# A change to a kernel

A Trainium2 kernel in raw Bass. Each change is traced through the code before it is run; then its result is given, and at the end why.

## The inputs

The reference program's inputs, by name, type and shape:

~~~text
x: float32 [32, 64, 128]
ctx_1024: float32 [32, 1601, 128]
mask_BxSxS2_bf1: bool [32, 64, 1601]
L0_xattn_Wq: float32 [128, 128]
L0_xattn_bq: float32 [128]
L0_xattn_Wk: float32 [128, 128]
L0_xattn_bk: float32 [128]
L0_xattn_Wv: float32 [128, 128]
L0_xattn_bv: float32 [128]
L0_xattn_Wo: float32 [128, 128]
L0_xattn_bo: float32 [128]
L0_attn_Wq: float32 [128, 128]
L0_attn_bq: float32 [128]
L0_attn_Wk: float32 [2, 128, 128]
L0_attn_bk: float32 [2, 128]
L0_attn_Wv: float32 [2, 128, 128]
L0_attn_bv: float32 [2, 128]
L0_attn_Wo: float32 [128, 128]
L0_attn_bo: float32 [128]
L0_attn_ln_g: float32 [128]
L0_attn_ln_b: float32 [128]
L0_ffn_gate_w: float32 [8, 128]
L0_ffn_expert_bias: float32 [8]
L0_ffn_w_up: float32 [8, 512, 128]
L0_ffn_w_down: float32 [8, 128, 512]
~~~

## The kernel

This version passes the check below. Parts that the changes do not touch are left out, as marked.

~~~python
from contextlib import ExitStack
import concourse.bass as bass
from concourse import mybir
F32 = mybir.dt.float32
BF16 = mybir.dt.bfloat16
U8 = mybir.dt.uint8
U16 = mybir.dt.uint16
I32 = mybir.dt.int32
ALU = mybir.AluOpType
ACT = mybir.ActivationFunctionType
AX = mybir.AxisListType
P = 128
NB, SQ, SK, D = 32, 64, 1601, 128
NH = 16
DH = D // NH
NPAIR = NH // 2
TOK = NB * SQ
NT = TOK // P
# ... lines 19 to 24 left out
M_SLICE = slice(49, 85, 7)
# ... lines 26 to 37 left out
E, I = 8, 512
# ... lines 39 to 44 left out
LATE_WEIGHTS = [
    ("x_bv", [P, 1], False), ("x_wo", [P, D], False), ("x_bo", [P, D], True),
    ("w5", [P, 5 * D], False), ("b5", [P, 5 * D], True), ("blocks", [P, D], False),
    ("ln_g", [P, 1], False), ("ln_b", [P, 1], False), ("a_wo", [P, D], False), ("a_bo", [P, D], True),
# ... lines 49 to 52 left out
class QueryPhase:
    def __init__(self, nc, ctx, drams, keep, room):
        self.nc, self.d, self.keep, self.room = nc, drams, keep, room
        sb = lambda n, s, d: ctx.enter_context(nc.sbuf_tensor(n, s, d))
        sem = lambda n: ctx.enter_context(nc.semaphore(n))
        self.wq, self.bq, self.bqs = sb("wq", [P, D], F32), sb("bq", [P, 1], F32), sb("bqs", [P, 1], F32)
        self.stats, self.mv = sb("stats", [P, NT, 6], F32), sb("mv", [P, NT, 2], F32)
        self.eps_t, self.expo, self.rstd = sb("eps_t", [P, NT], F32), sb("expo", [P, NT], F32), sb("rstd", [P, NT], F32)
# ... lines 61 to 70 left out
        self.fmin_done, self.fsum_done, self.ok_done, self.okm_done, self.flag_done, self.cst = (
            sem("fmin_done"), sem("fsum_done"), sem("ok_done"), sem("okm_done"), sem("flag_done"), sem("cst"))
# ... lines 73 to 77 left out
    def load_x(self, sp):
# ... lines 79 to 84 left out
        sp.dma_start(x_sb[:, 4:NT, :], xv[:, 4:NT, :]).then_inc(self.x_in[1], 16)
# ... lines 86 to 94 left out
    def gpsimd(self, pool, meanwhile):
        nc = self.nc
        pool.memset(self.keep["ones_f"][:, :], 1.0).then_inc(self.cst, 1)
        pool.memset(self.eps_t[:, :], EPS).then_inc(self.cst, 1)
        pool.memset(self.expo[:, :], -0.5).then_inc(self.cst, 1)
        pool.wait_ge(self.cst, 3)
        for n, (t0, t1) in enumerate(((0, 4), (4, NT))):
            meanwhile(n)
            pool.wait_ge(self.var_done, t1)
            nc.gpsimd.tensor_tensor(self.rstd[:, t0:t1], self.mv[:, t0:t1, 1], self.eps_t[:, t0:t1], ALU.add)\
                .then_inc(self.cst, 1)
            pool.wait_ge(self.cst, 4 + n)
            nc.gpsimd.tensor_tensor(self.rstd[:, t0:t1], self.rstd[:, t0:t1], self.expo[:, t0:t1], ALU.pow)\
                .then_inc(self.rstd_done, 1)
    def vector(self, dve):
        nc, x_sb, xn = self.nc, self.keep["x_sb"], self.room["xn"]
        for n, (t0, t1) in enumerate(((0, 4), (4, NT))):
# ... lines 112 to 118 left out
        nc.vector.tensor_scalar(self.bqs[:, :], self.bq[:, :], DH ** -0.5, None, ALU.mult).then_inc(self.bqs_done, 1)
        nc.vector.tensor_copy(self.keep["ident_b"][:, :], self.keep["ident"][:, :]).then_inc(self.identb_done, 1)
        for n, (t0, t1) in enumerate(((0, 4), (4, NT))):
            dve.wait_ge(self.rstd_done, n + 1)
            for t in range(t0, t1):
                nc.vector.tensor_scalar(xn[:, t * D:(t + 1) * D], x_sb[:, t, :], self.mv[:, t, 0:1],
                                        self.rstd[:, t:t + 1], ALU.subtract, ALU.mult).then_inc(self.xn_done, 1)
        qf, rest = self.room["qf"], self.rest
        for g in range(4):
            s = slice(512 * g, 512 * g + 512)
# ... lines 129 to 141 left out
    def check_mask(self, dve):
# ... lines 143 to 147 left out
        nc.vector.scalar_tensor_tensor(out=self.ok_b[:, :], in0=self.fsum[:, :], scalar=257.0 * self.piece,
                                       in1=self.ok_a[:, :], op0=ALU.is_equal, op1=ALU.mult).then_inc(self.ok_done, 1)
# ... lines 150 to 173 left out
    def tensor(self, pe, g):
# ... lines 175 to 180 left out
        for t in range(4 * g, 4 * g + 4):
            last = nc.tensor.transpose(ps_t[g % 2][:, (t % 4) * P:(t % 4 + 1) * P], xn[:, t * D:(t + 1) * D],
# ... lines 183 to 189 left out
    def count_true(self, pe):
        pe.wait_ge(self.ok_done, 3)
        pe.wait_ge(self.cst, 1)
# ... lines 193 to 202 left out
LOADS = {-47: "ctx", -28: "k_write", -26: "k_read", -5: "m_rows"}
# ... lines 204 to 224 left out
        if b is not None and (kind, b, n) not in PRIMED:
# ... lines 226 to 240 left out
def cross_attention(nc, keep, drams, w, late_in):
# ... lines 242 to 244 left out
    with ExitStack() as ctx:
        sb = lambda n, s, d: ctx.enter_context(nc.sbuf_tensor(n, s, d))
        psb = lambda n: ctx.enter_context(nc.psum_tensor(n, [P, 512], F32))
        sem = lambda n: ctx.enter_context(nc.semaphore(n))
        wk, wv, bk = sb("wk", [P, D], F32), sb("wv", [P, D], F32), sb("bk", [P, 1], F32)
# ... lines 250 to 279 left out
        score = ctx.enter_context(nc.psum_tensor("score", [P, 2, 512], F32))
        maxps = [ctx.enter_context(nc.psum_tensor(f"maxps{i}", [P, 2, 512], F32)) for i in range(2)]
        pvps, misc = psb("pvps"), psb("misc")
        query = QueryPhase(nc, ctx, drams, keep, {
# ... lines 284 to 290 left out
        cst, ones_in, xb_done = sem("cst1"), [sem(f"ones_in{i}") for i in range(NB3)], sem("xb_done")
# ... lines 292 to 294 left out
        v_done, v_evac = sem("v_done"), sem("v_evac")
# ... lines 296 to 328 left out
        def rows_of(j):
            return slice(ROW0 + j, ROW0 + j + 15 * ROW_STEP + 1, ROW_STEP)
# ... lines 331 to 335 left out
        def sync_program(sp):
# ... lines 337 to 384 left out
            with sp.If(query.all_true(sp)):
# ... lines 386 to 388 left out
                for pos in range(FIRST, LAST):
# ... lines 390 to 393 left out
                    for off, what in LOADS.items():
                        b = batch_at(pos, off)
                        if b is None or (b < 2 and what in ("k_write", "k_read")) or (what == "ctx" and b < NB3):
                            continue
                        if what == "ctx":
                            sp.wait_ge(v_done, (b - NB3 + 1) * 4)
# ... lines 400 to 410 left out
            with sp.Else():
                def body(b, r, half, known):
                    if known != 0:
                        sp.wait_ge(v_done, b * 4)
# ... lines 415 to 436 left out
        def pool_program(pool):
# ... lines 438 to 492 left out
            for t in range(NT):
                last = nc.gpsimd.tensor_tensor(keep["x_sb"][:, t, :], keep["x_sb"][:, t, :], w["x_bo"][:, :], ALU.add)
            last.then_inc(xb_done, 1)
            pool.wait_ge(xb_done, 1)
            for g in range(NE):
                pool.wait_ge(e_var, 4 * g + 4)
                mine = slice(4 * g, 4 * g + 4)
                nc.gpsimd.tensor_tensor(query.rstd[:, mine], query.mv[:, mine, 1], query.eps_t[:, mine], ALU.add)\
# ... lines 501 to 504 left out
        def scalar_program(act):
# ... lines 506 to 521 left out
            def early(kind, g):
                if kind == "att":
                    if g == 0:
                        act.wait_ge(late_in, LATE)
                        act.wait_ge(v_done, NB * 4)
# ... lines 527 to 589 left out
        def vector_program(dve):
# ... lines 591 to 595 left out
            def split_m(b, first):
# ... lines 597 to 605 left out
                nc.vector.tensor_scalar(at(0), heads(mx), -1.0, None, ALU.mult).then_inc(m_chain, 1)
                dve.wait_ge(m_chain, b * 4 + 2)
                nc.vector.scalar_tensor_tensor(out=heads(mrest), in0=heads(mx), scalar=-1.0, in1=at(0),
                                               op0=ALU.mult, op1=ALU.subtract).then_inc(m_chain, 1)
# ... lines 610 to 613 left out
            def evac_v(b, g, p, used):
                t0, t1 = VG[g]
                n = keys_of(t1 - 1)
                dve.wait_ge(v_done, b * 4 + (g + 1))
# ... lines 618 to 626 left out
            def norm_o(b, r, p):
# ... lines 628 to 631 left out
                for a in range(2):
                    dst = att[64 * p:64 * p + 64, bass.ds(r * D, D)].rearrange("q (p a d) -> q p a d", a=2, d=DH)
                    nc.vector.tensor_tensor(
                        dst[:, :, a, :], back[64 * a:64 * a + 64, :, a * DH:(a + 1) * DH],
                        rec[64 * a:64 * a + 64, :].unsqueeze(2).to_broadcast([64, NPAIR, DH]),
                        ALU.mult).then_inc(att_done, 1)
            def early(kind, g):
                if kind == "sum":
                    if g == 0:
                        dve.wait_ge(xb_done, 1)
                        dve.wait_ge(v_done, NB * 4)
                    dve.wait_ge(e_wo_ps, g + 1)
                    nc.vector.tensor_tensor(x_sb[:, 4 * g:4 * g + 4, :], e_wo_bank.rearrange("p (t d) -> p t d", d=D),
                                            x_sb[:, 4 * g:4 * g + 4, :], ALU.add).then_inc(e_sum, 1)
# ... lines 646 to 651 left out
                else:
                    dve.wait_ge(e_rstd, g + 1)
                    for t in e_tiles(g):
                        last = nc.vector.tensor_scalar(ctxT[1][:, t * P:(t + 1) * P], x_sb[:, t, :],
                                                       query.mv[:, t, 0:1], query.rstd[:, t:t + 1],
                                                       ALU.subtract, ALU.mult)
                    last.then_inc(e_xn, 1)
            nc.vector.memset(tiny[:, :], 1e-9).then_inc(cst, 1)
# ... lines 660 to 665 left out
            last.then_inc(cst, 1)
# ... lines 667 to 685 left out
            with dve.Else():
                def body(b, r, half, known):
# ... lines 688 to 708 left out
                    for t in range(KT):
                        n = keys_of(t)
                        for h in range(2):
                            at = lambda a: a[0:n, :].rearrange("k (h q) -> k h q", q=SQ)
                            hs = slice(h * 512, h * 512 + 512)
# ... lines 714 to 730 left out
        def tensor_program(pe):
# ... lines 732 to 737 left out
            def v_proj(b, g, buf):
# ... lines 739 to 743 left out
                last.then_inc(v_done, 1)
            def max_step(b, s, buf, queries, first):
# ... lines 746 to 751 left out
                for a in range(2):
                    rows = slice(64 * a, 64 * a + 64)
                    for side in range(2):
                        pair = 2 * quad + side
                        last = nc.tensor.matmul(maxps[s % 2][64 * side:64 * side + 64, a, 0:w], queries[rows, pair, :],
                                                kst[buf][rows, pair, lo:lo + w], start=True, stop=True)
# ... lines 758 to 764 left out
            def scores(b, t, buf, queries, into=score):
                n = keys_of(t)
                for pair in range(NPAIR):
                    for a in range(2):
                        rows = slice(64 * a, 64 * a + 64)
                        last = nc.tensor.matmul(into[0:n, a, pair * SQ:(pair + 1) * SQ],
                                                kst[buf][rows, pair, t * P:t * P + n], queries[rows, pair, :],
# ... lines 772 to 839 left out
            with pe.If(query.all_true(pe)):
# ... lines 841 to 870 left out
                def value_tile(tile):
                    if 0 <= tile < TILES:
                        b, t = divmod(tile, KT)
                        p_v(b, t, b % 2, tile % NPR, b == 0)
                pe.wait_ge(cst, 2)
                for pos in range(FIRST, LAST):
                    for tile in SCORES_AT.get(pos, (pos,)):
                        score_tile(tile)
                    for tile in values_at(pos):
                        value_tile(tile)
                    other(pos)
                    maxima(pos)
                    for kind, g in EARLY_PE.get(pos, ()):
                        early(kind, g)
            with pe.Else():
                def body(b, r, half, known):
                    prev = ("v", 0, 1) if known == 0 else ("o", b - 1, 0)
                    work = [("k", j) for j in range(NCH)] + [("v", g) for g in range(4)]
                    if known == 1:
                        pe.wait_ge(ctx_in[0], 32)
                    for kind, n in work[NCH + 2:] if known == 0 else work[NCH:] if known == 1 else work:
                        evacuated(pe, *prev)
                        if kind == "k":
                            k_proj(b, b, n, 0)
                        else:
                            v_proj(b, n, 0)
                        prev = (kind, b, n)
                    pe.wait_ge(cst, 2)
                    keys_in(pe, b)
                    pe.wait_ge(qe_in, b * 96 + 96)
                    pe.wait_ge(m_zeroed, b * 16 + 16)
                    if not isinstance(b, int):
                        pe.sem_inc(max_begun, 1)
                    for s in range(16):
                        max_step(b, s, 0, qe, known == 0)
                    evacuated(pe, *prev)
                    m_rows(b)
                    evacuated(pe, "m", b, 0)
                    for h in range(2):
                        if h:
                            pe.wait_ge(fill_evac, b * 2 + 1)
                        nc.tensor.matmul(misc[:, :], m_ones[:, h, :], mrows[:, :, :], start=True, stop=True)\
                            .then_inc(fill_done, 1)
                    pe.wait_ge(m_in, b * 16 + 16)
                    for t in range(KT):
                        if not (known == 0 and t == 0):
                            pe.wait_ge(exp_done, b * KT + t)
                        scores(b, t, 0, qe)
                        p_v(b, t, 0, t % 2, known == 0)
                    pe.wait_ge(fill_evac, b * 2 + 2)
                    o_back(b)
                pe.wait_ge(sel_done, 4)
                batches(pe, body)
                for pos in EARLY_PE:
                    for kind, g in EARLY_PE[pos]:
                        early(kind, g)
        block = ctx.enter_context(nc.Block())
        @block.sync
        def _(sp):
            sync_program(sp)
        @block.gpsimd
        def _(pool):
            pool_program(pool)
        @block.scalar
        def _(act):
            scalar_program(act)
        @block.vector
        def _(dve):
            vector_program(dve)
        @block.tensor
        def _(pe):
            tensor_program(pe)
def self_attention(nc, w, keep, load_expert):
    (x_sb, att, xnT, xn1, xn3T, logit, ident, late_in) = keep
    NG, GT = 4, 4
    QK, VV = 3 * D, 2 * D
    G8 = QK // DH
    with ExitStack() as ctx:
        sb = lambda n, s: ctx.enter_context(nc.sbuf_tensor(n, s, F32))
        psb = lambda n: ctx.enter_context(nc.psum_tensor(n, [P, 512], F32))
# ... lines 951 to 957 stand in the diff
        state = sb("state", [P, NT, 2 * D])
        qT = sb("qT", [P, TOK])
        on, onT = xn1, attT
        stats, mv = sb("stats1", [P, 3, NT, 6]), sb("mv1", [P, 3, NT, 2])
        rstd, epsv, minus_half = sb("rstd1", [P, 3, NT]), sb("epsv", [P, GT]), sb("minus_half", [P, GT])
# ... lines 963 to 970 stand in the diff
        stat_done, var_done, rstd_done = sem("stat1"), sem("var1"), sem("rstd1_done")
        eps_add = sem("eps_add")
        n_done, cst, x1b_done, wsum_done = sem("n_done"), sem("cst2"), sem("x1b_done"), sem("wsum_done")
        th_done, w_done, sq_done, ss_done, root_done, nrm_add, inv_done, k_ready = (
            sem("th_done"), sem("w_done"), sem("sq_done"), sem("ss_done"), sem("root_done"), sem("nrm_add"),
            sem("inv_done"), sem("k_ready"))
        g_done, st1, state_done = sem("g_done"), sem("st1"), sem("state_done")
        gate_done, logit_done = sem("gate_done"), sem("logit_done")
# ... lines 979 to 985 stand in the diff
        grp = lambda g: slice(GT * g, GT * g + GT)
        nth = lambda rnd, g: 0 if rnd == 0 else 1 + (rnd - 1) * NG + g
        T_Q, T_ON, T_X3 = 2, 2 + NG, 2 + 2 * NG
        @block.sync
        def _(sp):
            for p in range(2):
                load_expert(sp, p, p)
        @block.gpsimd
# ... lines 994 to 1002 stand in the diff
                    pool.wait_ge(var_done, (n + 1) * GT)
                    nc.gpsimd.tensor_tensor(rstd[:, rnd, grp(g)], mv[:, rnd, grp(g), 1], epsv[:, :], ALU.add)\
                        .then_inc(eps_add, 1)
                    pool.wait_ge(eps_add, n + 1)
                    nc.gpsimd.tensor_tensor(rstd[:, rnd, grp(g)], rstd[:, rnd, grp(g)], minus_half[:, :], ALU.pow)\
                        .then_inc(rstd_done, 1)
            rstds(0)
# ... lines 1010 to 1021 stand in the diff
                    last = nc.gpsimd.tensor_tensor(x_sb[:, t, :], x_sb[:, t, :], w["a_bo"][:, :], ALU.add)
                last.then_inc(x1b_done, 1)
            rstds(1)
            rstds(2)
        @block.scalar
        def _(act):
            act.wait_ge(late_in, LATE)
            def out_of_psT(n, dst, scale=None, bias=None):
                act.wait_ge(t_done, n + 1)
                if bias is None:
                    nc.scalar.activation(dst, psT[n % 2][:, :], ACT.Copy).then_inc(t_evac, 1)
                elif scale is None:
                    nc.scalar.activation(dst, psT[n % 2][:, :], ACT.Identity, bias=bias).then_inc(t_evac, 1)
                else:
                    nc.scalar.activation(dst, psT[n % 2][:, :], ACT.Identity, bias=bias, scale=scale).then_inc(t_evac, 1)
            part = lambda a, g: a[:, 512 * g:512 * g + 512]
            out_of_psT(0, part(attT, NG - 1), bias=w["x_bv"][:, 0:1])
            def square(g):
                act.wait_ge(w_done, g + 1)
                if g >= 2:
                    act.wait_ge(ss_done, g - 1)
                nc.scalar.activation(sq[:, g % 2, :, :], y[:, grp(g), :], ACT.Square, bias=1.0).then_inc(sq_done, 1)
            for g in range(NG):
# ... lines 1045 to 1051 stand in the diff
                if g:
                    square(g - 1)
                if g == 1:
                    out_of_psT(1, part(xnT, NG - 1))
            square(NG - 1)
            for g in range(NG):
                act.wait_ge(ss_done, g + 1)
                nc.scalar.activation(nrm[:, grp(g), :], ss[:, grp(g), :], ACT.Sqrt).then_inc(root_done, 1)
            for g in range(NG):
                out_of_psT(T_Q + g, part(qT, g))
            for g in range(NG):
                out_of_psT(T_ON + g, part(onT, g), scale=w["ln_g"][:, 0:1], bias=w["ln_b"][:, 0:1])
            for g in range(NG):
                out_of_psT(T_X3 + g, part(xn3T, g))
        @block.vector
        def _(dve):
            dve.wait_ge(late_in, LATE)
            for j in range(5):
                last = nc.vector.tensor_tensor(wsum[:, cols(j)], w["w5"][:, cols(j)], ident[:, :], ALU.add)
            last.then_inc(wsum_done, 1)
            def statistics(rnd, g, src):
                n = nth(rnd, g)
                for t in tiles(g):
                    nc.vector.bn_stats(stats[:, rnd, t, :], src(t)).then_inc(stat_done, 1)
                dve.wait_ge(stat_done, (n + 1) * GT)
                for t in tiles(g):
                    nc.vector.bn_aggr(mv[:, rnd, t, :], stats[:, rnd, t, :]).then_inc(var_done, 1)
            def normalise(rnd, g, src, dst):
                n = nth(rnd, g)
                dve.wait_ge(rstd_done, n + 1)
                for t in tiles(g):
                    last = nc.vector.tensor_scalar(dst[:, t, :], src(t), mv[:, rnd, t, 0:1], rstd[:, rnd, t:t + 1],
                                                   ALU.subtract, ALU.mult)
                last.then_inc(n_done, 1)
            dve.wait_ge(m_done, 1)
            nc.vector.tensor_tensor(x_sb[:, grp(NG - 1), :], psM[1][:, :].rearrange("p (t d) -> p t d", d=D),
                                    x_sb[:, grp(NG - 1), :], ALU.add).then_inc(m_evac, 1)
            dve.wait_ge(m_evac, 1)
            statistics(0, NG - 1, lambda t: x_sb[:, t, :])
            def biases(g):
                for t in tiles(g):
                    dve.wait_ge(p_done, t + 1)
                    nc.vector.tensor_tensor(y[:, t, :], q_of(t)[:, 0:QK], w["b5"][:, 0:QK], ALU.add).then_inc(y_done, 1)
            def silu(g):
                dve.wait_ge(th_done, g + 1)
                nc.vector.scalar_tensor_tensor(out=y[:, grp(g), :], in0=th[:, grp(g), :], scalar=1.0,
                                               in1=y[:, grp(g), :], op0=ALU.add, op1=ALU.mult).then_inc(w_done, 1)
            def sum_squares(g):
                dve.wait_ge(sq_done, g + 1)
                nc.vector.tensor_reduce(ss[:, grp(g), :].rearrange("p t h -> p (t h)"),
                                        sq[:, g % 2, :, :].rearrange("p t (h d) -> p (t h) d", d=DH), AX.X, ALU.add)\
                    .then_inc(ss_done, 1)
            for g in range(NG + 2):
                if g < NG:
                    biases(g)
                if g == 0:
                    normalise(0, NG - 1, lambda t: x_sb[:, t, :], xn1)
                if 1 <= g < NG + 1:
                    silu(g - 1)
                if g >= 2:
                    sum_squares(g - 2)
            for g in range(NG):
                dve.wait_ge(root_done, g + 1)
                flat = nrm[:, grp(g), :].rearrange("p t h -> p (t h)")
                nc.vector.tensor_scalar(flat, flat, 2e-6, None, ALU.add).then_inc(nrm_add, 1)
            def invert(g):
                dve.wait_ge(nrm_add, g + 1)
                flat = nrm[:, grp(g), :].rearrange("p t h -> p (t h)")
                nc.vector.reciprocal(flat, flat).then_inc(inv_done, 1)
            def by_norms(g):
                dve.wait_ge(inv_done, g + 1)
                heads = y[:, grp(g), :].rearrange("p t (h d) -> p (t h) d", d=DH)
                flat = nrm[:, grp(g), :].rearrange("p t h -> p (t h)")
                nc.vector.scalar_tensor_tensor(
                    out=heads, in0=heads, scalar=1.0, in1=flat.unsqueeze(2).to_broadcast([P, GT * G8, DH]),
# ... lines 1127 to 1141 stand in the diff
                if g + 1 < NG:
                    invert(g + 1)
                if g < NG:
                    by_norms(g)
                if g:
                    states(g - 1)
            for g in range(NG):
                dve.wait_ge(m_done, 1 + g + 1)
                statistics(1, g, lambda t: o_of(g)[:, cols(t % GT)])
                if g:
                    normalise(1, g - 1, lambda t: o_of(g - 1)[:, cols(t % GT)], on)
            normalise(1, NG - 1, lambda t: o_of(NG - 1)[:, cols(t % GT)], on)
            dve.wait_ge(t_done, T_X3)
            for g in range(NG):
                dve.wait_ge(m_done, 1 + NG + g + 1)
                dve.wait_ge(x1b_done, g + 1)
                nc.vector.tensor_tensor(x_sb[:, grp(g), :], psM[g % 2][:, :].rearrange("p (t d) -> p t d", d=D),
                                        x_sb[:, grp(g), :], ALU.add).then_inc(m_evac, 1)
                dve.wait_ge(m_evac, 1 + g + 1)
                statistics(2, g, lambda t: x_sb[:, t, :])
                if g:
                    normalise(2, g - 1, lambda t: x_sb[:, t, :], on)
            normalise(2, NG - 1, lambda t: x_sb[:, t, :], on)
            dve.wait_ge(gate_done, NG)
            nc.vector.tensor_tensor(
                logit[:, :, :], psQ[:, 0:NT * E].rearrange("p (t e) -> p t e", e=E),
                w["ebias"][:, :].unsqueeze(1).to_broadcast([P, NT, E]), ALU.add).then_inc(logit_done, 1)
            dve.wait_ge(logit_done, 1)
        @block.tensor
        def _(pe):
            pe.wait_ge(late_in, LATE)
            def into_psT(n, src, g):
                if n >= 2:
                    pe.wait_ge(t_evac, n - 1)
                for t in tiles(g):
                    last = nc.tensor.transpose(psT[n % 2][:, cols(t % GT)], src(t), ident[:, :])
                last.then_inc(t_done, 1)
            def into_psM(read_out, lhsT, rhs, g, ready):
                if g >= 2:
                    pe.wait_ge(m_evac, read_out + g - 1)
                pe.wait_ge(t_evac, ready)
                for t in tiles(g):
                    last = nc.tensor.matmul(psM[g % 2][:, cols(t % GT)], lhsT[:, cols(t)], rhs, start=True, stop=True)
                last.then_inc(m_done, 1)
            def project(t):
                if t >= 2:
                    pe.wait_ge(y_done, t - 1)
                nc.tensor.matmul(q_of(t)[:, 0:QK], xnT[:, cols(t)], wsum[:, 0:QK], start=True, stop=True)
                if t >= 2:
                    pe.wait_ge(v_copied, t - 1)
                nc.tensor.matmul(v_of(t)[:, 0:VV], xnT[:, cols(t)], wsum[:, QK:QK + VV], start=True, stop=True)\
                    .then_inc(p_done, 1)
            into_psT(0, lambda t: att[:, cols(t)], NG - 1)
            pe.wait_ge(wsum_done, 1)
            for t in range(2):
                project(t)
            pe.wait_ge(t_evac, 1)
            for t in tiles(NG - 1):
                last = nc.tensor.matmul(psM[1][:, cols(t % GT)], attT[:, cols(t)], w["x_wo"][:, :], start=True, stop=True)
            last.then_inc(m_done, 1)
            for t in range(2, 2 * GT):
                project(t)
            pe.wait_ge(n_done, 1)
            into_psT(1, lambda t: xn1[:, t, :], NG - 1)
            for t in range(2 * GT, NT):
                if t == 3 * GT:
                    pe.wait_ge(t_evac, 2)
                project(t)
            for g in range(NG):
# ... lines 1211 to 1222 stand in the diff
                pe.wait_ge(state_done, min(NT, GT * (g + 1) + 2))
                if g < 2:
                    pe.wait_ge(m_evac, 1)
                for t in tiles(g):
                    for b in range(2):
                        last = nc.tensor.matmul(o_of(g)[64 * b:64 * b + 64, cols(t % GT)],
                                                qT[:, t * P + 64 * b:t * P + 64 * b + 64], state[:, t, b * D:(b + 1) * D],
                                                start=True, stop=True)
                last.then_inc(m_done, 1)
            for g in range(NG):
                pe.wait_ge(n_done, 1 + g + 1)
                into_psT(T_ON + g, lambda t: on[:, t, :], g)
            for g in range(NG):
                into_psM(1, onT, w["a_wo"][:, :], g, T_ON + g + 1)
            def gate(g):
                pe.wait_ge(t_evac, T_X3 + g + 1)
                pe.wait_ge(state_done, NT)
                for t in tiles(g):
                    last = nc.tensor.matmul(psQ[:, t * E:(t + 1) * E], xn3T[:, cols(t)], w["gate"][:, :],
                                            start=True, stop=True)
                last.then_inc(gate_done, 1)
            for g in range(NG):
                pe.wait_ge(n_done, 1 + NG + g + 1)
                into_psT(T_X3 + g, lambda t: on[:, t, :], g)
                if g:
                    gate(g - 1)
            gate(NG - 1)
def experts(nc, keep, load_expert, out_d):
    (x_sb, xn3, xn3T, logit, before, wup, wdn, up_in) = keep
    TB = TOK // 512
    with ExitStack() as ctx:
        sb = lambda n, s: ctx.enter_context(nc.sbuf_tensor(n, s, F32))
        psb = lambda n: ctx.enter_context(nc.psum_tensor(n, [P, 512], F32))
        sem = lambda n: ctx.enter_context(nc.semaphore(n))
        hT = [sb(f"hT{i}", [P, IC, 512]) for i in range(2)]
        acc = sb("acc", [P, NT, D])
        ex, pr = sb("ex", [P, NT, E]), sb("pr", [P, NT, E])
        top, tot, rtot = sb("top", [P, NT]), sb("tot", [P, NT]), sb("rtot", [P, NT])
        above, ties, rank = sb("above", [P, NT, E, E]), sb("ties", [P, NT, E, E]), sb("rank", [P, NT, E])
        kept, tot2, sw = sb("kept", [P, NT, E]), sb("tot2", [P, NT]), sb("sw", [P, NT * E])
        swe = [sb(f"swe{i}", [P, NT]) for i in range(2)]
        stats, mv = sb("stats3", [P, NT, 6]), sb("mv3", [P, NT, 2])
        rstd, epsv, minus_half = sb("rstd3", [P, NT]), sb("epsv3", [P, 4]), sb("minus_half3", [P, 4])
        ps_up = [psb(f"ps_up{i}") for i in range(4)]
        ps_dn = [psb(f"ps_dn{i}") for i in range(2)]
        exp_done, chain, swe_done = sem("gexp_done"), sem("gate_chain"), sem("swe_done")
        up_done, gelu_done, dn_done, acc_done = sem("up_done"), sem("gelu_done"), sem("dn_done"), sem("acc_done")
        acc_zero, res_done = sem("acc_zero"), sem("res_done")
        sub_done, cst, eps_add, rstd_done = sem("sub_done"), sem("cst3"), sem("eps_add3"), sem("rstd3_done")
        stat_done, var_done, n_done, y_done, stored = sem("stat3"), sem("var3"), sem("n3"), sem("y3"), sem("stored")
        block = ctx.enter_context(nc.Block())
        def pairs(eng, body, last_apart=False):
            for p in range(2):
                body(p, 0, p, p)
            with eng.Fori(1, E // 2 - last_apart) as r:
                for p in range(2):
                    body(r * 2 + p, r, p, None)
            if last_apart:
                for p in range(2):
                    body(E - 2 + p, E // 2 - 1, p, E - 2 + p)
        @block.sync
        def _(sp):
            def body(e, r, p, known):
                if known is None:
                    sp.wait_ge(dn_done, e * TB - TB)
                    load_expert(sp, e, p)
            pairs(sp, body)
            out_v = out_d.rearrange("(t p) d -> p t d", p=P)
            for g in range(4):
                sp.wait_ge(y_done, g + 1)
                sp.dma_start(out_v[:, 4 * g:4 * g + 4, :], acc[:, 4 * g:4 * g + 4, :]).then_inc(stored, 16)
            sp.wait_ge(stored, 64)
        @block.scalar
        def _(act):
            act.wait_ge(sub_done, 1)
            nc.scalar.activation(ex[:, :, :], logit[:, :, :], ACT.Exp).then_inc(exp_done, 1)
            def body(e, r, p, known):
                for tb in range(TB):
                    for c in range(IC):
                        act.wait_ge(up_done, e * (TB * IC) + (tb * IC + c + 1))
# ... lines 1303 to 1307 left out
        def _(pool):
            nc.gpsimd.tensor_tensor(x_sb[:, :, :], x_sb[:, :, :], xn3[:, :, :], ALU.add).then_inc(res_done, 1)
            pool.memset(epsv[:, :], EPS).then_inc(cst, 1)
            pool.memset(minus_half[:, :], -0.5).then_inc(cst, 1)
            pool.wait_ge(cst, 2)
            for g in range(4):
                pool.wait_ge(var_done, 4 * (g + 1))
                s = slice(4 * g, 4 * g + 4)
                nc.gpsimd.tensor_tensor(rstd[:, s], mv[:, s, 1], epsv[:, :], ALU.add).then_inc(eps_add, 1)
# ... lines 1317 to 1319 left out
        def _(dve):
# ... lines 1321 to 1325 left out
            by_e = lambda a: a[:, :].unsqueeze(2).to_broadcast([P, NT, E])
# ... lines 1327 to 1330 left out
            then_wait(nc.vector.tensor_reduce(tot[:, :], ex[:, :, :], AX.X, ALU.add))
            then_wait(nc.vector.reciprocal(rtot[:, :], tot[:, :]))
            then_wait(nc.vector.tensor_tensor(pr[:, :, :], ex[:, :, :], by_e(rtot), ALU.mult))
            of_j = pr[:, :, :].unsqueeze(2).to_broadcast([P, NT, E, E])
            of_e = pr[:, :, :].unsqueeze(3).to_broadcast([P, NT, E, E])
            nc.vector.tensor_tensor(above[:, :, :, :], of_j, of_e, ALU.is_gt)
            then_wait(nc.vector.tensor_tensor(ties[:, :, :, :], of_j, of_e, ALU.is_equal))
            then_wait(nc.vector.tensor_tensor(ties[:, :, :, :].rearrange("p t e j -> p t (e j)"),
                                              ties[:, :, :, :].rearrange("p t e j -> p t (e j)"),
                                              before[:, :].unsqueeze(1).to_broadcast([P, NT, E * E]), ALU.mult))
            then_wait(nc.vector.tensor_tensor(above[:, :, :, :], above[:, :, :, :], ties[:, :, :, :], ALU.add))
            then_wait(nc.vector.tensor_reduce(rank[:, :, :], above[:, :, :, :], AX.X, ALU.add))
            then_wait(nc.vector.scalar_tensor_tensor(out=kept[:, :, :], in0=rank[:, :, :], scalar=2.0,
                                                     in1=pr[:, :, :], op0=ALU.is_lt, op1=ALU.mult))
            then_wait(nc.vector.tensor_reduce(tot2[:, :], kept[:, :, :], AX.X, ALU.add))
            then_wait(nc.vector.tensor_scalar(tot2[:, :], tot2[:, :], 1e-6, None, ALU.add))
            then_wait(nc.vector.reciprocal(tot2[:, :], tot2[:, :]))
            then_wait(nc.vector.tensor_tensor(sw[:, :].rearrange("p (e t) -> p t e", e=E), kept[:, :, :],
                                              by_e(tot2), ALU.mult))
            dve.wait_ge(acc_zero, 1)
            def body(e, r, p, known):
                if not (known is not None and known < 2):
                    dve.wait_ge(acc_done, e * TB - TB)
                nc.vector.tensor_copy(swe[p][:, :], sw[:, bass.ds(e * NT, NT)]).then_inc(swe_done, 1)
                dve.wait_ge(swe_done, e + 1)
                for tb in range(TB):
# ... lines 1357 to 1359 left out
                    for j in range(4):
                        t = 4 * tb + j
                        last = nc.vector.scalar_tensor_tensor(
                            out=acc[:, t, :], in0=ps_dn[tb % 2][:, j * P:(j + 1) * P], scalar=swe[p][:, t:t + 1],
                            in1=acc[:, t, :], op0=ALU.mult, op1=ALU.add)
# ... lines 1365 to 1374 left out
            def finish(g):
                dve.wait_ge(rstd_done, g + 1)
                for t in range(4 * g, 4 * g + 4):
                    last = nc.vector.tensor_scalar(acc[:, t, :], acc[:, t, :], mv[:, t, 0:1], rstd[:, t:t + 1],
                                                   ALU.subtract, ALU.mult)
                last.then_inc(n_done, 1)
                dve.wait_ge(n_done, g + 1)
                s = slice(4 * g, 4 * g + 4)
                dve.wait_ge(res_done, 1)
                nc.vector.tensor_tensor(acc[:, s, :], acc[:, s, :], x_sb[:, s, :], ALU.add).then_inc(y_done, 1)
# ... lines 1385 to 1412 left out
def build(nc, a, out_d):
    with ExitStack() as ctx:
        sb = lambda n, s, d: ctx.enter_context(nc.sbuf_tensor(n, s, d))
        x_sb = sb("x_sb", [P, NT, D], F32)
        ident = sb("ident", [P, P], F32)
        att = sb("att", [P, NT * D], F32)
# ... lines 1419 to 1425 left out
        late_in = ctx.enter_context(nc.semaphore("late_in"))
# ... lines 1427 to 1429 left out
        xn1 = sb("xn1", [P, NT, D], F32)
        logit = sb("logit", [P, NT, E], F32)
        wup = [sb(f"wup{i}", [P, I], F32) for i in range(2)]
        wdn = [sb(f"wdn{i}", [P, IC, D], F32) for i in range(2)]
        up_in = [ctx.enter_context(nc.semaphore(f"up_in{i}")) for i in range(2)]
# ... lines 1435 to 1439 left out
def kernel(**inputs):
# ... lines 1441 to 1445 left out
    by_pair = lambda w: w.reshape(NPAIR, 2, DH, -1).transpose(1, 2, 0, 3).reshape(D, -1)
    row, col = (lambda v: v.reshape(1, -1)), (lambda v: v.reshape(-1, 1))
    wk, bk, wv, bv = (n["L0_attn_" + s] for s in ("Wk", "bk", "Wv", "bv"))
    host = {
        "x": n["x"].reshape(TOK, D),
# ... lines 1451 to 1459 left out
        "b5": row(np.concatenate([n["L0_attn_bq"], bk[0], bk[1], bv[0], bv[1]])),
# ... lines 1461 to 1473 left out
    out = nc.dram_tensor("out", (TOK, D), F32, kind="ExternalOutput").ap()
    build(nc, aps, out)
    r = run_bass_kernel_spmd(nc, [arrays], core_ids=[0])
    return r.results[0]["out"].reshape(NB, SQ, D)
~~~

## The check

Each version is built for the chip and then run in the instruction-level simulator with its race detector on. The run must end, and the outputs must be finite and agree with the reference within bounds. A version can fail by a data race, a semaphore race, a deadlock, NaN or inf, wrong values, a read of memory that it has not written, or a refusal by the build. The simulator fills memory that was never written with NaN and refuses most reads of bytes that still belong to an earlier tile.

## Change 1, to the kernel above

~~~diff
--- before.py
+++ after.py
@@ -951,7 +951,7 @@
         sem = lambda n: ctx.enter_context(nc.semaphore(n))
         attT = sb("attT", [P, TOK])
         y, v_raw = sb("y", [P, NT, QK]), [sb(f"v_raw{i}", [P, VV]) for i in range(4)]
-        vv = sb("vv", [P, NT, 2, 2, D])
+        vv = sb("vv", [P, NT, 2, D])
         th, sq = sb("th", [P, NT, QK]), sb("sq", [P, 2, GT, QK])
         ss, nrm = sb("ss", [P, NT, G8]), sb("nrm", [P, NT, G8])
         st = sb("st", [P, 2, 2 * D])
@@ -963,8 +963,10 @@
         wsum = sb("wsum", [P, 5 * D])
         psT = [psb(f"psT{i}") for i in range(2)]
         psM = [psb(f"psM{i}") for i in range(2)]
-        psQ, psV = psb("psQ"), psb("psV")
-        psG = [psb(f"psG{i}") for i in range(2)]
+        psQV = ctx.enter_context(nc.psum_tensor("psQV", [P, 2, 512], F32))
+        psGG = ctx.enter_context(nc.psum_tensor("psGG", [P, 2, 512], F32))
+        psQ, psV = psQV[:, 0, :], psQV[:, 1, :]
+        psG = [psGG[:, i, :] for i in range(2)]
         t_done, t_evac = sem("t_done"), sem("t_evac")
         m_done, m_evac = sem("m_done"), sem("m_evac")
         p_done, y_done, v_copied, v_done = sem("p_done"), sem("y_done"), sem("v_copied"), sem("vv_done")
@@ -979,7 +981,7 @@
         block = ctx.enter_context(nc.Block())
         q_of = lambda t: (psQ, psG[0])[t % 2]
         v_of = lambda t: (psV, psG[1])[t % 2]
-        g_of = lambda t: (psG[0], psG[1], psQ, psV)[t % 4]
+        g_of = lambda t, k: (psGG, psQV)[t // 2 % 2][:, :, (t % 2 * 2 + k) * D:(t % 2 * 2 + k + 1) * D]
         o_of = lambda g: (psM[0], psM[1], psG[0], psG[1])[g]
         cols = lambda t: slice(t * P, (t + 1) * P)
         tiles = lambda g: range(GT * g, GT * g + GT)
@@ -994,9 +996,8 @@
         def _(pool):
             pool.memset(epsv[:, :], EPS).then_inc(cst, 1)
             pool.memset(minus_half[:, :], -0.5).then_inc(cst, 1)
-            pool.memset(vv[:, :, :, :, :].rearrange("p t k b d -> p (t k b d)"), 0.0).then_inc(cst, 1)
             pool.wait_ge(late_in, LATE)
-            pool.wait_ge(cst, 3)
+            pool.wait_ge(cst, 2)
             def rstds(rnd):
                 for g in range(NG) if rnd else (NG - 1,):
                     n = nth(rnd, g)
@@ -1010,12 +1011,10 @@
             pool.wait_ge(rstd_done, 1)
             for t in range(NT):
                 pool.wait_ge(v_copied, t + 1)
-                for b in range(2):
-                    rows = slice(64 * b, 64 * b + 64)
-                    nc.gpsimd.tensor_tensor(
-                        vv[rows, t, :, b, :], v_raw[t % 4][rows, :].rearrange("p (k d) -> p k d", k=2),
-                        w["b5"][rows, QK:QK + VV].rearrange("p (k d) -> p k d", k=2), ALU.add).then_inc(v_done, 1)
-            pool.wait_ge(v_done, 2 * NT)
+                nc.gpsimd.tensor_tensor(
+                    vv[:, t, :, :], v_raw[t % 4][:, :].rearrange("p (k d) -> p k d", k=2),
+                    w["b5"][:, QK:QK + VV].rearrange("p (k d) -> p k d", k=2), ALU.add).then_inc(v_done, 1)
+            pool.wait_ge(v_done, NT)
             pool.wait_ge(n_done, 1)
             for g in range(NG):
                 for t in tiles(g):
@@ -1045,7 +1044,7 @@
                 for t in tiles(g):
                     act.wait_ge(p_done, t + 1)
                     if t >= 4:
-                        act.wait_ge(v_done, 2 * t - 6)
+                        act.wait_ge(v_done, t - 3)
                     nc.scalar.activation(v_raw[t % 4][:, :], v_of(t)[:, 0:VV], ACT.Copy).then_inc(v_copied, 1)
                 act.wait_ge(y_done, (g + 1) * GT)
                 nc.scalar.activation(th[:, grp(g), :], y[:, grp(g), :], ACT.Tanh, scale=0.5).then_inc(th_done, 1)
@@ -1127,15 +1126,17 @@
                     op0=ALU.add, op1=ALU.mult).then_inc(k_ready, 1)
             def states(g):
                 for t in tiles(g):
-                    dve.wait_ge(g_done, t + 1)
+                    dve.wait_ge(g_done, t // 2 * 2 + 2)
                     if t >= 2:
                         dve.wait_ge(state_done, t - 1)
                     nc.vector.tensor_tensor(
                         st[:, t % 2, :].rearrange("p (b d) -> p b d", b=2),
-                        g_of(t)[:, 0:2 * D].rearrange("p (b d) -> p b d", b=2),
+                        g_of(t, 0),
                         w["blocks"][:, :].unsqueeze(1).to_broadcast([P, 2, D]), ALU.mult).then_inc(st1, 1)
                     dve.wait_ge(st1, t + 1)
-                    nc.vector.tensor_tensor(state[:, t, :], g_of(t)[:, 2 * D:4 * D], st[:, t % 2, :], ALU.mult)\
+                    nc.vector.tensor_tensor(
+                        state[:, t, :].rearrange("p (b d) -> p b d", b=2), g_of(t, 1),
+                        st[:, t % 2, :].rearrange("p (b d) -> p b d", b=2), ALU.mult)\
                         .then_inc(state_done, 1)
             invert(0)
             for g in range(NG + 1):
@@ -1211,12 +1212,15 @@
                 pe.wait_ge(k_ready, g + 1)
                 into_psT(T_Q + g, lambda t: y[:, t, 0:D], g)
                 for t in tiles(g):
-                    pe.wait_ge(v_done, 2 * t + 2)
-                    if t >= 4:
-                        pe.wait_ge(state_done, t - 3)
+                    pe.wait_ge(v_done, t + 1)
+                    if t >= 4 and t % 2 == 0:
+                        pe.wait_ge(state_done, t - 2)
                     for k in range(2):
-                        last = nc.tensor.matmul(g_of(t)[:, k * 2 * D:(k + 1) * 2 * D], y[:, t, (1 + k) * D:(2 + k) * D],
-                                                vv[:, t, k, :, :].rearrange("p b d -> p (b d)"), start=True, stop=True)
+                        for b in range(2):
+                            rows = slice(64 * b, 64 * b + 64)
+                            last = nc.tensor.matmul(g_of(t, k)[:, b, :],
+                                                    y[rows, t, (1 + k) * D:(2 + k) * D], vv[rows, t, k, :],
+                                                    start=True, stop=True)
                     last.then_inc(g_done, 1)
             for g in range(NG):
                 pe.wait_ge(t_evac, T_Q + g + 1)
~~~

### Trace

**Step 1, inventory.**
- `vv`: shape drops from [P, NT, 2, 2, D] to [P, NT, 2, D].
- PSUM: `psQ`, `psV` become views of `psQV` [P, 2, 512]; `psG` becomes views of `psGG` [P, 2, 512].
- `g_of(t, k)`: a [P, 2, 128] view over both banks of one pair of tiles.
- Pool: the `vv` memset is gone, and the `cst` wait goes from 3 to 2.
- Pool V add: one instruction over 128 partitions, `v_done` +1 per tile; final wait NT.
- ACT: `v_done` wait becomes t-3.
- DVE `states`: waits `g_done` for the whole pair; operands are 3-D.
- PE: waits `v_done` t+1 and `state_done` t-2 at even t; four matmuls with K=64 per tile.

**Step 2, space and names.** Banks: psT 2, psM 2, psQV 2, psGG 2, total 8, as before. Each [P, 2, 512] fp32 tensor holds 2 KiB per partition per middle index, so each view is exactly one bank. `score` and `maxps` already have that shape. SBUF use shrinks. Slicing a view again, as in `q_of(t)[:, 0:QK]`, is the same kind of access as `dst[:, :, a, :]` on a rearranged pattern. The legality question ends there.

**Step 3, the removed memset.** Could a byte of `vv` now be read unwritten? Old zeros filled the off-block halves. The new add writes `vv[:, t, :, :]`, all 128 partitions and 256 columns for each of 16 tiles. PE reads `vv[rows, t, k, :]` only. Nothing remains uncovered. `cst` now receives two increments, and its only wait is `pool.wait_ge(cst, 2)`.

**Step 4, `v_done` values.** Pool adds 1 after tile t, so tile t is ready at t+1.
- PE: t=0 waits 1, t=7 waits 8, t=15 waits 16.
- ACT, overwriting `v_raw[t % 4]`: t=4 needs tile 0 added and waits 1; t=15 needs tile 11 and waits 12.
- Pool's last wait is 16, which is the total.

All three old users of the doubled count were converted. The add reads `b5` after `late_in`, and `v_raw` after `v_copied` t+1; both are SBUF, legal for Pool.

**Step 5, arithmetic.** Old column block b had nonzero `vv` only in rows 64b to 64b+63. The new matmul contracts exactly those rows into `g_of(t, k)[:, b, :]`. lhsT is [64, 128], rhs is [64, 128], output is [128, 128]. DVE multiplies k=0 by `blocks` broadcast to [P, 2, D] into `st` as (b d), then k=1 by `st` into `state` as (b d). The layout expected by `state[:, t, b * D:(b + 1) * D]` is kept.

**Step 6, bank map.** t=0: psGG columns 0-127 (k=0) and 128-255 (k=1). t=1: psGG 256-511. t=2, 3: psQV. t=4, 5: psGG again. t=14, 15: psQV. The middle index b is the bank. Each matmul stays within one bank.

**Step 7, row tiles.** K=64 matmuls at rows 0 and 64 are different row tiles, which can run together. Could they write one bank? b=0 always goes to bank 0 of the pair and b=1 to bank 1, so within G work no bank sees two row tiles. This respects the Trainium skill's PSUM page, which forbids different row tiles from accessing one bank at once. Each matmul is its own start/stop group, so clearing written bits for a neighbour's columns loses no partial sum. The increment sits on the last of four matmuls; the skill's TensorE page says matmuls complete in program order, across row tiles too, so it covers the other three.

**Step 8, PE against DVE in a shared bank.** Two tiles share banks, so would DVE read tile 0 while PE writes tile 1? `dve.wait_ge(g_done, t // 2 * 2 + 2)` gives 2 for t=0, 1; 4 for t=2, 3; 16 for t=14, 15. In the other direction t=4 waits `state_done` 2, so tiles 0 and 1 are consumed; t=5 is behind that wait; t=6 waits 4; t=14 waits 12. Both reads of tile t precede its `state_done`, since the second waits `st1`. Both directions close.

**Step 9, first G writes.** t=0 now writes both psGG banks, whereas psG[1] was formerly first rewritten at t=1. Previous readers are the y add of tile 15 and ACT's copy of v tile 15. PE first waits `k_ready` 1. That descends from `inv_done`, `nrm_add` and `root_done` 1, whose Sqrt ACT issues after `square(NG - 1)`, itself behind `w_done` 4, `th_done` 4 and `y_done` 16. The copy of tile 15 precedes that Tanh in ACT's queue, which the skill's TensorE page calls strict FIFO; a full DVE round trip separates it from the Sqrt. psQV at t=2 has the same chain for tile 14.

**Step 10, later users of these banks.** `o_of(2)` is psG[0]: `state_done` is awaited at min(16, 14) = 14, so tiles 12 and 13, the last psGG tiles, are read. Tiles 14 and 15 live in psQV. `o_of(3)` waits 16. `gate` in psQ waits NT. G writes themselves precede these on PE, and their completion is implied by the DVE reads.

**Step 11, deadlock.** Group 0 on PE needs only `k_ready` 1 and `v_done`, and gives `g_done` 4. DVE at g=1 runs `by_norms(1)`, then `states(0)`, asking for `g_done` 2 and 4. PE group 1 needs `k_ready` 2, then `state_done` 2 and 4, all from `states(0)`. Pairs never straddle a group. Last: `states(3)` needs 16, while PE t=14 needs `state_done` 12 from `states(2)`. No cycle.

**Step 12, DVE operands.** Each `tensor_tensor` has one PSUM input and one SBUF input, with SBUF output; the PSUM read steps 512 elements across banks in the same partitions. The one-PSUM-input rule holds. `st[:, t % 2, :]` reuse is still behind `state_done` t-1.

**Step 13, weighing.** No fault was found. The riskiest new access is DVE reading one tile of a two-tile bank pair beside PE writes; it is closed by `dve.wait_ge(g_done, t // 2 * 2 + 2)` and `pe.wait_ge(state_done, t - 2)`. Residual doubt lies in fp32 matmuls at row 64. The forecast is that the version passes.

Verdict before the run: it passes the check (chance of passing: 91 in 100).

### Result

The version passed the check.

## Why change 1 passed

A near version failed with a data race:

~~~text
PsumBankConflict: PSUM bank conflict (core 0): DVE READ(psGG) and the earlier PE WRITE(psGG) both use PSUM bank 6, partitions 0-31, and nothing orders them: the earlier instruction is PE instruction #12880 and engine DVE is only synchronized with PE instructions through #12877.
Prior Instruction I-25816 :  PE Matmult out=[dt.float32@psGG_set+384:[[1024, 128], [1, 128]]] in=[dt.float32@vv_set+384:[[4096, 64], [1, 128]], dt.float32@y_set+640:[[6144, 64], [1, 128]]] start_tensor_calc=True stop_tensor_calc=True tile_size=(64, 128) tile_position=(0, 0) 
[cut]
~~~

From that version to this one:

~~~diff
--- before.py
+++ after.py
@@ -1127,5 +1127,5 @@
             def states(g):
                 for t in tiles(g):
-                    dve.wait_ge(g_done, t + 1)
+                    dve.wait_ge(g_done, t // 2 * 2 + 2)
                     if t >= 2:
                         dve.wait_ge(state_done, t - 1)
@@ -1214,6 +1214,6 @@
                 for t in tiles(g):
                     pe.wait_ge(v_done, t + 1)
-                    if t >= 4:
-                        pe.wait_ge(state_done, t - 3)
+                    if t >= 4 and t % 2 == 0:
+                        pe.wait_ge(state_done, t - 2)
                     for k in range(2):
                         for b in range(2):
~~~

The pass holds because a pair of tiles is treated as one owner of two PSUM banks. `g_of` puts tiles 0 and 1 in the same two banks of `psGG`, at different columns. The PSUM page states that two engines collide on a bank and quadrant even at disjoint columns, so column separation does not help.

`dve.wait_ge(g_done, t // 2 * 2 + 2)` makes DVE wait until PE has finished both tiles. `if t >= 4 and t % 2 == 0` with `pe.wait_ge(state_done, t - 2)` makes PE wait until DVE has read both, before it starts the next pair there.

The near version waited for `t + 1`. The message's matmul has `psGG_set+384`, `vv_set+384` and `y_set+640`, which decode to tile 1, k = 1, b = 0. DVE was synchronized only through #12877, likely the last matmul of tile 0, so the read is likely tile 0's, and #12880 was unordered.

Its PE wait, `state_done, t - 3`, had the reverse gap: at t = 4 it asked for 1, leaving tile 1's reads open. The message does not show that half.

The half-row matmuls are also kept apart: b picks both the row tile and the bank, so two row tiles never share one bank.

The trace in hindsight. The forecast was right. Step 8 decided it: DVE waits 2 for tiles 0 and 1 and 16 for tiles 14 and 15, while PE waits 2 at t = 4 and 12 at t = 14; both sets recount correctly. Step 7 closed the row-tile risk and step 9 the first overwrite of the projection banks. The run settles for the simulator the doubt left in step 13, fp32 matmuls starting at row 64, and step 2's nested PSUM views. Behaviour on a chip was not run.

To carry over. When several tiles are packed into one PSUM bank that PE writes and another engine reads, check that the waits in both directions cover every tile sharing the bank, whatever columns each uses.
